# A change to a kernel

A Trainium2 kernel in Tile. Each change is traced through the code before it is run; then its result is given, and at the end why.

## The inputs

From the reference program:

~~~python
kernel_name = 'mk_gnn_preln_d1_gnn_r8_674e66'
~~~

The reference program's inputs, by name, type and shape:

~~~text
x: float32 [6250, 128]
src: int32 [200000]
dst: int32 [200000]
edge_attr_4: float32 [200000, 4]
L0_gnn_t_emb: float32 [512]
L0_gnn_c1_w1: float32 [260, 128]
L0_gnn_c1_b1: float32 [128]
L0_gnn_c1_g: float32 [128]
L0_gnn_c1_bt: float32 [128]
L0_gnn_c1_w2: float32 [128, 128]
L0_gnn_c1_b2: float32 [128]
L0_gnn_c2_w1: float32 [260, 128]
L0_gnn_c2_b1: float32 [128]
L0_gnn_c2_g: float32 [128]
L0_gnn_c2_bt: float32 [128]
L0_gnn_c2_w2: float32 [128, 128]
L0_gnn_c2_b2: float32 [128]
L0_gnn_tm_w: float32 [512, 128]
L0_gnn_tm_b: float32 [128]
L0_gnn_n1_g: float32 [128]
L0_gnn_n1_b: float32 [128]
L0_gnn_n2_g: float32 [128]
L0_gnn_n2_b: float32 [128]
L0_gnn_qw: float32 [128, 128]
L0_gnn_qb: float32 [128]
L0_gnn_kw: float32 [128, 128]
L0_gnn_kb: float32 [128]
L0_gnn_vw: float32 [128, 128]
L0_gnn_vb: float32 [128]
L0_gnn_ew: float32 [4, 8]
L0_gnn_eb: float32 [8]
L0_gnn_ow: float32 [128, 128]
L0_gnn_ob: float32 [128]
L0_gnn_an_g: float32 [128]
L0_gnn_an_b: float32 [128]
~~~

## The kernel

This version passes the check below. Parts that the changes do not touch are left out, as marked.

~~~python
from contextlib import ExitStack
import concourse.bass as bass
import concourse.tile as tile
from concourse import mybir, bass_isa
from concourse.masks import make_identity
from concourse._compat import with_exitstack
FP = mybir.dt.float32
BF = mybir.dt.bfloat16
I32 = mybir.dt.int32
AF = mybir.ActivationFunctionType
ALU = mybir.AluOpType
AX = mybir.AxisListType
# ... lines 13 to 16 left out
PSUM = bass.MemoryType.PSUM
DRAM = bass.MemoryType.DRAM
P = 128
D = 128
H = 8
HD = 16
NT = 1
CH = NT * P
TPC = 8
EPC = TPC * P
# ... lines 27 to 38 stand in the diff
DB = D + H
PITCH = D + 4
VK = H * (HD + 1)
KV = 2 * D
EPS = 1e-5
BIG = 1e30
PAD_DST = 1 << 20
@with_exitstack
def kernel_body(ctx: ExitStack, tc: tile.TileContext, x, src, dst, eat, w, out):
# ... lines 48 to 50 left out
    NCH = -(-EI // TPC)
    EW = NCH * TPC
    NW = -(-N // P)
    FULL = N // P
    TAIL = N - FULL * P
    const = ctx.enter_context(tc.tile_pool(name="const", bufs=1))
    tab = ctx.enter_context(tc.tile_pool(name="tab", bufs=1))
    dram = ctx.enter_context(tc.tile_pool(name="dram", bufs=1, space=DRAM))
    gpc = ctx.enter_context(ExitStack())
    GB = 4
    gp_conv = gpc.enter_context(tc.tile_pool(name="gpc", bufs=GB))
    hpc = gpc.enter_context(tc.tile_pool(name="hpc", bufs=1))
# ... lines 63 to 82 left out
    nc.vector.tensor_scalar(minus_p, iota_p, -1.0, None, ALU.mult)
# ... lines 84 to 88 left out
    def centre(pool, t, n):
        mean = pool.tile([P, 2 * H], FP, name="mean")
        np_ = t.shape[0]
        nc.vector.tensor_reduce(mean[:np_, :n], t.rearrange("p (g c) -> p g c", c=HD), AX.X, ALU.add)
        nc.vector.scalar_tensor_tensor(
            t.rearrange("p (g c) -> p g c", c=HD), mean[:np_, :n, None].to_broadcast([np_, n, HD]),
            -1.0 / HD, t.rearrange("p (g c) -> p g c", c=HD), ALU.mult, ALU.add)
    rows = {}
    def load_row(queue, name):
        v = w[name]
        rows[name] = (const if name in ("ob", "an_g", "an_b") else hpc).tile([P, D], FP, name=f"r_{name}")
        queue.dma_start(
            out=rows[name], in_=bass.AP(tensor=v.tensor, offset=v.offset, ap=[[0, P], [1, D]]))
# ... lines 102 to 108 left out
    T = flat.rearrange("p (w h c) -> p w h c", h=H, c=HD + 1)
# ... lines 110 to 114 left out
    b_d = {i: dram.tile([NW * P, D], FP, name=f"b_d{i}") for i in (1, 2)}
    kv_d = dram.tile([NW * P, KV], FP, name="kv_d")
# ... lines 117 to 154 left out
    with tc.tile_pool(name="node0", bufs=1) as np_, tc.tile_pool(name="prep", bufs=1) as pp, \
            tc.tile_pool(name="rot", bufs=3) as rt, tc.tile_pool(name="rows", bufs=2) as rp, \
            tc.tile_pool(name="ps_t", bufs=3, space=PSUM) as pst, \
            tc.tile_pool(name="ps_o", bufs=4, space=PSUM) as pso:
        A = h0
# ... lines 160 to 198 left out
        for a in range(0, NW, 4):
# ... lines 200 to 212 left out
            tp = pst.tile([P, 4, P], FP, name="tp")
            for i in range(m):
                nc.tensor.transpose(tp[:, i, :], A[:, a + i, :], ident)
            tT = np_.tile([P, 4, P], FP, name=f"tT{a}")
# ... lines 217 to 238 left out
        for a, (m, tT) in keep.items():
            o = pso.tile([P, 4, P], FP, name="o")
            for i in range(m):
                nc.tensor.matmul(o[:, i, :], lhsT=tT[:, i, :], rhs=wab[1][:, :D], start=True, stop=True)
            b = rt.tile([P, 4, D], FP, name="a0")
            nc.scalar.copy(b[:, :m, :], o[:, :m, :])
            last = nc.sync.dma_start(out=by_node(a_d[1], a, m), in_=b[:, :m, :])
        low = pp.tile([P, NCH], FP, name="low")
        nc.vector.tensor_scalar(low, redm[:, 0, :], -1.0, None, ALU.mult)
# ... lines 248 to 251 left out
        def over(t, c):
            return t[:, c, None].to_broadcast([P, c.stop - c.start, TPC])
        def relative(c):
            r, m = by_chunk(rel)[:, c, :], by_chunk(main)[:, c, :]
            nc.vector.tensor_tensor(r, by_chunk(d_f)[:, c, :], over(low, c), ALU.subtract)
            nc.vector.scalar_tensor_tensor(m, r, float(RN), over(good, c), ALU.is_lt, ALU.mult)
            nc.vector.scalar_tensor_tensor(r, r, 1.0, m, ALU.add, ALU.mult)
            nc.vector.tensor_scalar(r, r, 1.0, None, ALU.subtract)
        by_quarter(relative, NCH)
        for k in range(0, EW, 4 * P):
            for _ in to_rows(rel, rel_d, 1.0, pst.tile([P, 4, P], FP, name="tp"),
# ... lines 263 to 276 left out
        by_quarter(lambda a: nc.vector.scalar_tensor_tensor(
            tmp[:, a], tmp[:, a], 1.0, main[:, a], ALU.add, ALU.mult), EW)
# ... lines 279 to 283 left out
    cols = {n: hpc.tile([P, 1], FP, name=f"k_{n}") for n in ("n1_g", "n1_b", "n2_g", "n2_b", "tm_b")}
    squares = {n: (const if n == "ow" else hpc).tile([P, D], FP, name=f"w_{n}") for n in ("c1_w2", "c2_w2", "ow")}
    qkv_t = hpc.tile([P, 3, D], FP, name="qkv_t")
    def spread(i):
        sizes, n = (TAILS[::-1], G) if i == 3 else ([GC] + [1] * 4, GC)
        rest, out = NCH, []
        while rest:
            out.insert(0, min(rest, sizes.pop(0) if sizes else n))
            rest -= out[0]
        return out
    def steps_of(i):
        ends, due, n = {}, {}, 0
        for m in spread(i):
            ends[n + m] = list(range(n, n + m))
            due.setdefault(n + m + (i == 3 or n < NCH - SOON), []).extend(ends[n + m])
# ... lines 299 to 304 left out
            k = -(-len(waiting) // steps)
            todo.append(waiting[:k])
            waiting = waiting[k:]
            left -= k
        return ends, todo
    def plan_batches(i):
        ends, todo = steps_of(i)
# ... lines 312 to 318 stand in the diff
    plans = {1: plan_batches(1), 3: plan_batches(3)}
    plans[2] = plans[1]
    at_i = {i: const.tile([1, max(len(plans[i]), 1)], I32, name=f"at_i{i}") for i in (1, 3)}
    for i in (1, 3):
        plans[i] = plan_batches(i)
    def deferred(dp, ps):
        def tiles(*names):
            return [dp.tile([P, EW], t, name=n) for n, t in names]
        i1, i2, f1, f2 = tiles(("i1", I32), ("i2", I32), ("f1", FP), ("f2", BF))
        def batches():
# ... lines 329 to 335 left out
            nc.vector.memset(zero, float(BN))
            for i in (1, 3):
                p = plans[i]
                if not p:
                    nc.vector.memset(last[i], 0.0)
                    continue
                row = dp.tile([1, NCH], FP, name="brow")
                for j, (_, k) in enumerate(p):
# ... lines 344 to 348 left out
                nc.vector.tensor_copy(last[i], row2[:, n - 1:n])
                nc.vector.tensor_scalar(row[:, :n], row2[:, :n], float(BN), 0.0, ALU.subtract, ALU.max)
                nc.vector.tensor_copy(at_i[i][:, :n], row[:, :n])
                yield
        def to_mend():
            for i in (1, 3):
                t = dp.tile([1, 2], FP, name="mend")
                q = dp.tile([1, 1], I32, name="mend_i")
                nc.vector.tensor_scalar(t[:, 0:1], last[i], -1.0, float(NWD + BN - 1), ALU.mult, ALU.add)
                nc.vector.tensor_copy(q, t[:, 0:1])
                nc.vector.tensor_scalar(q, q, BN.bit_length() - 1, None, ALU.arith_shift_right)
                nc.vector.tensor_copy(t[:, 0:1], q)
                nc.vector.tensor_scalar(t[:, 1:2], most, float(NWD // BN) / NCH, None, ALU.mult)
# ... lines 362 to 365 left out
        last = {i: dp.tile([1, 1], FP, name=f"last{i}") for i in (1, 3)}
# ... lines 367 to 371 left out
        def bank():
            return ps.tile([P, 4, P], FP, name="nd", tag="nd")
        def as_row(t, to):
            for k in range(0, NCH, P):
                n = min(P, NCH - k)
                tp = bank()
                nc.tensor.transpose(tp[:n, 0, :], t[:, k:k + n], ident)
                yield
                col = dp.tile([P, 1], FP, name="col")
                nc.vector.tensor_reduce(col[:n], tp[:n, 0, :], AX.X, ALU.max)
                yield
                tp = bank()
                nc.tensor.transpose(tp[:1, 0, :n], col[:n], ident[:n, :n])
                yield
                nc.vector.tensor_copy(to[:, k:k + n], tp[:1, 0, :n])
                yield
        def in_rows(t, d_):
            for c in range(0, NCH, P):
                n = min(P, NCH - c)
                for a in range(0, TPC, 4):
                    tp = bank()
                    for j in range(4):
                        nc.tensor.transpose(tp[:n, j, :], by_chunk(t)[:, c:c + n, a + j], ident)
# ... lines 395 to 431 left out
        def time():
# ... lines 433 to 441 left out
            tp = bank()
# ... lines 443 to 449 left out
            tp = bank()
# ... lines 451 to 498 left out
        by_quarter(lambda a: nc.vector.scalar_tensor_tensor(
            f1[:, a], f1[:, a], float(N), f1[:, a], ALU.is_lt, ALU.mult), EW)
# ... lines 501 to 508 left out
        nc.vector.scalar_tensor_tensor(row[:, 2, :], row[:, 2, :], 1.0, row[:, 0, :], ALU.add, ALU.mult)
        nc.vector.tensor_copy(trips_i, row[:, 2, :])
        nc.vector.tensor_reduce(most, row[:, 2, :], AX.X, ALU.max)
        nc.vector.tensor_scalar(most, most, 0.5, float(NCH), ALU.is_gt, ALU.mult)
# ... lines 513 to 520 left out
        by_quarter(lambda a: nc.vector.scalar_tensor_tensor(
            f1[:, a], f1[:, a], 1.0, f2[:, a], ALU.add, ALU.mult), EW)
# ... lines 523 to 532 left out
    WHY = "a window of the table, by the prep above"
    def value(t, c, engine, top):
        return nc.values_load(t[0:1, c:c + 1] if isinstance(c, int) else t[0:1, bass.ds(c, 1)],
                              engines=[engine], min_val=0, max_val=top,
                              skip_runtime_bounds_check_because=WHY)
    class Numbers:
        def __init__(self, t, engine, top):
            self.t, self.engine, self.top, self.of = t, engine, top, {}
        def __getitem__(self, c):
            if c not in self.of:
                m = min(4, NCH - c)
                _, got = nc.values_load_multi_w_load_instructions(
                    self.t[0:1, c:c + m], engines=[self.engine], min_val=0, max_val=self.top,
                    skip_runtime_bounds_check_because=WHY)
                self.of = dict(zip(range(c, c + m), got))
            return self.of[c]
    class Chunk:
        oh = pe = v = None
    def by_rows():
        span, first = -(-P // ROWS), LG + 3
        return list(range(first + span, NCH - 1, span)), span
    class Rows:
# ... lines 555 to 560 stand in the diff
            if self.chunks:
                self.list_of(self.chunks[0])
        def list_of(self, c):
            t = self.pool.tile([1, P], I32, name="row_at")
            col = c * TPC + TPC - 1
            nc.sync.dma_start(out=t, in_=src[:, col:col + 1].rearrange("p o -> o p"))
            self.at[c] = t
        def step(self, n):
            if n in self.starts:
                c = self.starts[n]
                self.now = [c, 0, self.pool.tile([P, self.width], FP, name="row_g")]
                self.got[c] = self.now[2]
                j = self.chunks.index(c) + 1
                if j < len(self.chunks):
                    self.list_of(self.chunks[j])
            if self.now:
                c, e, t = self.now
                m = min(ROWS, P - e)
                _, at = nc.values_load_multi_w_load_instructions(
# ... lines 580 to 586 stand in the diff
        def put(self, k):
            if k.c in self.got:
                nc.scalar.copy(k.g[:, TPC - 1, :self.width], self.got.pop(k.c))
    def load_group(c, pools):
        n = min(LG, NCH - c)
        m = min(n * TPC, EI - c * TPC)
        t = pools["ohT"].tile([P, LG, EPC], FP, name="ohT")
        f = t.rearrange("p c e -> p (c e)")
        nc.sync.dma_start(
            out=f[:WN, :m * P],
            in_=rel_d[c * TPC:c * TPC + m, :].rearrange("t p -> (t p)")[None, :].to_broadcast([WN, m * P]))
        nc.sync.dma_start(out=f[WN:KW, :m * P], in_=eat[:, c * EPC:c * EPC + m * P])
        pools[c // LG] = t
    def loads(c, pools, rows_d, ahead):
        k = Chunk()
        k.c = c
        k.nt = min(TPC, EI - c * TPC)
# ... lines 604 to 608 left out
        first = pools["low"][c]
        nc.sync.dma_start(out=k.pk[:RN, :D], in_=rows_d[bass.ds(first, RN), :])
        g = c + (LG if ahead == 1 else 1)
        if g % LG == 0 and g < NCH:
            load_group(g, pools)
        k.ohT = pools[c // LG][:, c % LG, :k.nt * P]
        return k
# ... lines 616 to 621 stand in the diff
            sem = lambda n: [tc.alloc_semaphore(f"{name}_{n}"), 0]
            self.first = [sem(f"f{j}") for j in range(bufs)]
            self.rest = [sem(f"r{t}") for t in range(1, TPC - 1)]
        def mark(self, h, c, t, last):
            key = f"{self.name}_{c}"
            if t == last:
                if t:
                    tc.declare_fence(h.ins, group=key)
                return
            tc.no_tile_sem_insts.add(h.ins.name)
            s = self.rest[t - 1] if t else self.first[c % self.bufs]
            if t and s[1]:
                h.wait_op(s[0], 16 * s[1], "sem-ge")
            h.then_inc(s[0], 16)
            s[1] += 1
            tc.add_to_no_dep_group(key, h.ins)
    def gather(k, g, table_d, ring=None, lone=()):
        behind = None
        n = k.nt - bool(ring and k.c in lone)
        for t in range(n):
            h = nc.gpsimd.indirect_dma_start(
                out=g[:, t, :table_d.shape[1]], out_offset=None, in_=table_d,
                in_offset=bass.IndirectOffsetOnAxis(ap=k.src[:, t:t + 1], axis=0))
            if ring is None:
                continue
            if behind is not None:
                tc.add_manual_dep(
                    h.ins, behind.name,
                    mybir.DependencyInfo(mybir.DependencyClass.NoSync, mybir.DependencyReason.DATA),
                    reason="one ring's order")
            behind = h.ins
            ring.mark(h, k.c, t, n - 1)
        return behind
    def follows(h, behind):
        tc.add_manual_dep(
            h.ins, behind.name,
            mybir.DependencyInfo(mybir.DependencyClass.NoSync, mybir.DependencyReason.DATA),
            reason="behind the gathers")
        return h
    def onehot(k, pools, iota):
        k.oh = pools["oh"].tile([P, TPC, P], FP, name="oh")
        return nc.vector.tensor_tensor(
            k.oh[:, :k.nt, :], iota[:, None, :].to_broadcast([P, k.nt, P]),
            k.dm[:, :, None].to_broadcast([P, k.nt, P]), ALU.is_equal)
    def mend(i, body, pools, batch):
        why = "a count of loops, by the prep above"
        some = nc.values_load(fix_i[i][0:1, 0:1], min_val=0, max_val=1, skip_runtime_bounds_check_because=why)
        with tc.For_i(0, some, 1):
            leftovers(body, pools)
            if NWD:
                n = nc.values_load(fix_i[i][0:1, 1:2], min_val=0, max_val=NWD // BN,
                                   skip_runtime_bounds_check_because=why)
                with tc.For_i(0, n, 1) as r:
                    batch(nc.s_assert_within(NWD - BN - r * BN, 0, NWD - BN, skip_runtime_bounds_check_because=WHY))
    def leftovers(body, pools):
        why = "a count of loops, by the prep above"
        nout = nc.values_load(nout_i[0:1, 0:1], min_val=0, max_val=EI // TPC,
                              skip_runtime_bounds_check_because=why)
        lp = pools["left"]
        def at(c, m):
            return slice(c * m, (c + 1) * m) if isinstance(c, int) else bass.ds(c * m, m)
        def one(c):
# ... lines 684 to 686 left out
            with tc.For_i(0, n, 1) as r:
                k = Chunk()
                k.nt = TPC
                k.ea = lp.tile([KE, EPC], FP, name="l_ea")
# ... lines 691 to 694 left out
                else:
                    k.src = lp.tile([P, TPC], I32, name="l_src")
# ... lines 697 to 714 left out
    def left_rows(k, pools, rows_d, bank):
        lp = pools["left"]
        k.rows = lp.tile([P, DB], FP, name="l_rows")
# ... lines 718 to 721 left out
        for a in range(0, TPC, BN):
            n = min(BN, TPC - a)
            tp = bank()
# ... lines 725 to 727 left out
    def in_order(start):
        last = {}
        for i in nc.cur_bb.bb.instructions[start:]:
            if i.engine in last:
                tc.add_manual_dep(
                    i, last[i.engine].name,
                    mybir.DependencyInfo(mybir.DependencyClass.NoSync, mybir.DependencyReason.DATA),
                    reason="in_order")
            if i.engine in ORDERED:
                last[i.engine] = i
    def pipeline(i, stage, aside=iter(())):
        start = len(nc.cur_bb.bb.instructions)
        ends, todo = steps_of(i)
        starts = {n: j for j, (n, _) in enumerate(plans[i])}
        ahead = stage.ahead
        ks, under_way, said = {}, [], {}
        def go_on(n, those):
            for g in those:
                if said.get(g) == "held" and n + 1 in ends:
                    continue
                said[g] = next(g, STOP)
                if said[g] is STOP:
                    under_way.remove(g)
        for c in range(ahead):
            ks[c] = stage.fetch(c)
            compared(ks[c])
        stage.products(ks[0])
        for n, seconds in enumerate(todo):
            if n + ahead < NCH:
                ks[n + ahead] = stage.fetch(n + ahead)
            stage.rows.step(n)
            if n + 1 < NCH and stage.soon:
                stage.products(ks[n + 1])
            run = [ks[c] for c in ends.get(n, ())]
            stage.root(run)
            early = stage.soon and n > NCH - SOON
# ... lines 764 to 766 left out
            if n + ahead < NCH and stage.soon:
                compared(ks[n + ahead])
            first = (lambda k: lambda: stage.first(k))(ks[n]) if n < NCH else None
            stage.then = [ks[c] for c in (todo[n + 1] if n + 1 < len(todo) else ()) if c in ks]
            if stage.second(run, [ks.pop(c) for c in seconds], first) and first:
                first()
            stage.finish()
            if n + ahead < NCH and not stage.soon:
                compared(ks[n + ahead])
            if n + 1 < NCH and not stage.soon:
                stage.products(ks[n + 1])
            if n < NCH:
                stage.early(ks, n, todo[n + 1])
            if n + 1 < NCH:
                stage.rows.put(ks[n + 1])
            if n in starts:
                for _ in aside:
                    pass
                under_way.append(stage.batch(starts[n]))
# ... lines 786 to 788 left out
            if n < NCH:
                stage.reduce(ks[n])
        stage.flush()
        for g in (*under_way, aside):
            for _ in g:
                pass
        in_order(start)
    class Nodes:
        def __init__(self, pool, bank):
            self.pool, self.bank = pool, bank
        def tile(self, m, tag, **kw):
            return self.pool.tile([P, BN, D], FP, name=f"n_{tag}", tag=tag, **kw)[:, :m, :]
        def in_bank(self, t, m):
            tp = self.bank()
# ... lines 803 to 815 stand in the diff
            for j in range(m):
                nc.tensor.matmul(o[:, j, :], lhsT=tT[:, j, :], rhs=rhs, start=True, stop=True)
            return o[:, :m, :]
        def squares_of(self, A, m):
            sq = self.tile(m, "x")
            nc.scalar.activation(sq, A, AF.Square)
            return sq.rearrange("p w (g c) -> p (w g) c", c=HD)
        def inverse(self, A, m):
            n = m * H
            v = A.rearrange("p w (g c) -> p (w g) c", c=HD)
            nc.vector.tensor_tensor(v, v, self.rs[:, :n, None].to_broadcast([P, n, HD]), ALU.mult)
        def with_row(self, A, m, r, op):
            nc.vector.tensor_tensor(A, A, rows[r][:, None, :].to_broadcast([P, m, D]), op)
        def scaled(self, A, m, g, b):
            self.inverse(A, m)
            self.with_row(A, m, g, ALU.mult)
            self.with_row(A, m, b, ALU.add)
    def rows_of(table_d, w, m):
        at = bass.ds(w * P, m * P) if not isinstance(w, int) else slice(w * P, (w + m) * P)
# ... lines 835 to 841 stand in the diff
            nc.vector.tensor_scalar(c[:, 0, :m], U[:, at, D], 1.0, None, ALU.max)
            nc.vector.tensor_scalar(c[:, 1, :m], U[:, at, D], 1.0, None, ALU.min)
            nc.vector.reciprocal(c[:, 0, :m], c[:, 0, :m])
            nc.vector.tensor_copy(cnt[:, :, at], c[:, :, :m])
        else:
            nc.vector.tensor_copy(c[:, :, :m], cnt[:, :, at])
        st = b.tile(m, "x")
        nc.vector.tensor_tensor(st, U[:, at, :D], c[:, 0, :m, None].to_broadcast([P, m, D]), ALU.mult)
        yield
        tT = b.turned(st, m)
        yield
        o = b.times(tT, m, squares[f"c{i}_w2"])
        yield
        A = b.tile(m, "A")
        for j in range(m):
            nc.vector.scalar_tensor_tensor(
                A[:, j, :], rows[f"c{i}_b2"], c[:, 1, j:j + 1], o[:, j, :], ALU.mult, ALU.add)
        sq = b.squares_of(A, m)
        yield "var"
        nc.vector.tensor_reduce(b.var(), sq, AX.X, ALU.add)
        yield "root"
        if i == 1 or last:
            b.inverse(A, m)
            h0T = b.in_bank(h0[:, at, :], m) if i == 2 else None
# ... lines 866 to 872 stand in the diff
            b.scaled(A, m, f"n{i}_g", f"n{i}_b")
            yield
            nc.scalar.activation(A, A, AF.Silu)
            yield
            nc.vector.tensor_tensor(A, A, h0[:, at, :], ALU.add)
            yield
            for _ in range(idle):
                yield
            nc.sync.dma_start(out=rows_of(h2_d, w, m), in_=A)
            tT = b.turned(A, m, "t")
        yield
        if i == 1:
            ends = ((wab[2][:, D:], None, b_d[2]), (wab[2][:, :D], None, a_d[2]))
        else:
            ends = ((qkv_t[:, 1, :], "kb", kv_d[:, :D]), (qkv_t[:, 2, :], "vb", kv_d[:, D:]),
                    (qkv_t[:, 0, :], "qb", a_d[3]))
# ... lines 889 to 895 stand in the diff
            t = b.tile(m, "o")
            if bias:
                nc.vector.tensor_tensor(t, o, rows[bias][:, None, :].to_broadcast([P, m, D]), ALU.add)
            else:
                nc.scalar.copy(t, o)
                yield
            done = d_, t
        if bias:
            yield
        nc.sync.dma_start(out=rows_of(done[0], w, m), in_=done[1])
        if i == 2 and last:
            nc.sync.dma_start(out=rows_of(h2_d, w, m), in_=b.turned(tT, m))
# ... lines 908 to 920 left out
    def attention_nodes(b, w, m, hx=None):
        at = span(w, m)
        rec = b.pool.tile([P, BN, H], FP, name="n_rec")[:, :m, :]
        nc.vector.tensor_scalar(rec, T[:, at, :, HD], 1e-6, None, ALU.max)
        nc.vector.reciprocal(rec, rec)
        st = b.tile(m, "x")
        nc.vector.tensor_tensor(
            st.rearrange("p w (h c) -> p w h c", c=HD), T[:, at, :, :HD],
            rec[:, :, :, None].to_broadcast([P, m, H, HD]), ALU.mult)
        whole = m if not isinstance(w, int) else min(m, FULL - w)
        rest = hx
        if rest is None:
            hx = residuals(b.pool, w, m, whole)
        yield
        tT = b.turned(st, m)
        yield "held"
        o = b.times(tT, m, squares["ow"])
        yield
        A = b.tile(m, "A")
        nc.vector.tensor_tensor(A, o, rows["ob"][:, None, :].to_broadcast([P, m, D]), ALU.add)
# ... lines 941 to 944 left out
        if rest is not None:
            b.with_row(A, m, "an_g", ALU.mult)
            yield "inverse"
        if rest is None:
# ... lines 949 to 952 left out
        else:
            b.inverse(A, m)
            nc.vector.tensor_tensor(A, A, rest, ALU.add)
# ... lines 956 to 960 left out
    def nodes_of(b, i, w, m, hx=None):
        return attention_nodes(b, w, m, hx) if i == 3 else conv_nodes(b, i, w, m, last=hx is not None)
    def own_root(b, var, n):
        sd = b.pool.tile([P, BN * H], FP, name="n_sd")
        nc.scalar.activation(sd[:, :n], var[:, :n], AF.Sqrt, bias=eps_t, scale=1.0 / HD)
        yield
        b.rs = b.pool.tile([P, BN * H], FP, name="n_rs")
        nc.vector.reciprocal(b.rs[:, :n], sd[:, :n])
    def with_root(b, batch):
        var = b.pool.tile([P, BN * H], FP, name="n_var")
        b.var = lambda: var
        for r in batch:
            yield r
            if r == "root":
                yield from own_root(b, var, BN * H)
    def batch_at_once(b, i, w):
# ... lines 977 to 983 stand in the diff
            going = []
            for a in range(0, n, 3):
                m = min(3, n - a)
                b = Nodes(lp_of(lp, a), lambda: ps.tile([P, BN, D], FP, name="ln_ps"))
                b.var = lambda v=var[:, a * H:(a + m) * H]: v
                b.rs = rs[:, a * H:(a + m) * H]
                going.append(nodes_of(b, i, NWD + a, m, hx if hx is True else hx[:, a:a + m, :]))
            while going:
                still = [(g, r) for g, r in ((g, next(g, StopIteration)) for g in going) if r is not StopIteration]
                if any(r == "root" for _, r in still):
                    nc.scalar.activation(sd, var, AF.Sqrt, bias=eps_t, scale=1.0 / HD)
                if any(r == ("inverse" if i == 3 else "root") for _, r in still):
                    nc.vector.reciprocal(rs, sd)
                going = [g for g, _ in still]
    class lp_of:
        def __init__(self, pool, a):
            self.pool, self.a = pool, a
        def tile(self, shape, dtype, name, tag=None):
            rot = {} if tag not in ("x", "o") else {"bufs": 2}
            return self.pool.tile(shape, dtype, name=f"{name}_{self.a}", tag=f"{tag or name}_{self.a}", **rot)
    def conv(i):
# ... lines 1005 to 1010 left out
        with ExitStack() as es:
            pool = lambda n, b, **kw: es.enter_context(tc.tile_pool(name=f"{n}{i}", bufs=b, **kw))
            pools = {"low": Numbers(lo_i, SP, N - 1), "ohT": pool("ohT", 2), "oh": pool("oh", 2),
                     "ps": pool("ps", 1, space=PSUM)}
            hp, gp, wk, vp = pool("hp", 1), gp_conv, pool("wk", 1), pool("vp", 2)
            ps_ = pools["ps"]
# ... lines 1017 to 1021 left out
            iota, gam, bet = (cps[:, j * D:(j + 1) * D] for j in range(3))
            rs_ps = cps[:, 3 * D:]
            for t, s in ((iota, iota_j), (gam, rows[f"c{i}_g"]), (bet, rows[f"c{i}_bt"])):
                nc.vector.tensor_copy(t, s)
            np_, nd = pool("np", 1), pool("nd", 1, space=PSUM)
            nodes = Nodes(np_of(np_, "A", "o"), lambda: nd.tile([P, BN, D], FP, name="nd", tag="nd"))
            rw = pool("rw", 2)
            side = es.enter_context(ExitStack())
            aside = iter(())
            if i == 1:
                aside = deferred(side.enter_context(tc.tile_pool(name="dp", bufs=1)), nd)
            def over_edges(r, n):
                return r[:, None, :].to_broadcast([P, n, D])
            def hidden(k, terms):
                k.m = ps_.tile([P, TPC, D], FP, name="m", tag="m", bufs=2)
# ... lines 1037 to 1040 left out
            def first(k, var, j):
                n = k.nt
                k.mt = k.h[:, :n, :D]
                nc.vector.tensor_tensor(k.mt, k.m[:, :n], k.g[:, :n], ALU.add)
                sq = wk.tile([P, TPC, D], FP, name="sq")
                nc.scalar.activation(sq[:, :n], k.mt, AF.Square)
                at = j * TPC * H
                return lambda: nc.vector.tensor_reduce(
                    var[:, at:at + n * H], sq[:, :n].rearrange("p t (g c) -> p (t g) c", c=HD), AX.X, ALU.add)
            NV = GC * TPC * H
            def deviations(n, var, also=0):
# ... lines 1052 to 1064 stand in the diff
                    nc.tensor.matmul(k.u[:, 0, :wide], lhsT=k.oh[:, t, :], rhs=k.h[:, t, :wide],
                                     start=(t == 0), stop=(t == k.nt - 1))
            def by_window(k):
                for q in range(2):
                    nc.scalar.activation(k.u[:, 1 + q, :wide], k.u[:, 0, :wide], AF.Copy,
                                         scale=mask[:, q, k.c:k.c + 1])
            def add_late(k):
                s = U[:, bass.ds(wins[k.c], 2), :wide]
                nc.vector.tensor_tensor(s, s, k.u[:, 1:, :wide], ALU.add)
            class Stage:
                ahead, soon = 2, True
                sums, late, roots, next = [], [], False, 0
                var, j, sd = None, 0, None
                def fetch(self, c):
                    k = loads(c, pools, a_d[i], self.ahead)
                    k.g = gp.tile([P, TPC, D], FP, name="g")
                    gather(k, k.g, b_d[i], ring, self.rows.chunks)
# ... lines 1082 to 1087 left out
                def first(self, k):
                    if self.j == 0:
                        self.var = vp.tile([P, NV + BN * H], FP, name="var")
                    k.reduce = first(k, self.var, self.j)
# ... lines 1092 to 1094 left out
                def early(self, ks, n, then):
                    for k in [ks[c] for c in sorted(ks) if c <= n and ks[c].oh is None][:1]:
                        if n == NCH - 1 or k.c <= self.next:
                            onehot(k, pools, iota)
                def root(self, run):
                    if run:
                        n = sum(k.nt for k in run) * H
                        self.sd = deviations(n, self.var, NV + BN * H - n if self.roots else 0)
                        self.j = 0
                def second(self, run, ks, first):
                    if run and ks and run[0].c <= ks[-1].c:
                        self.inverse(run)
                        run = []
                    for k in ks:
# ... lines 1109 to 1120 stand in the diff
                            self.late.append(self.sums.pop())
                        self.sums.append(k)
                    self.inverse(run)
                    return True
                def inverse(self, run):
                    if run:
                        n = sum(k.nt for k in run) * H
                        nc.vector.reciprocal(rs_ps[:, :n], self.sd[:, :n])
                        for j, k in enumerate(run):
                            k.rs = rs_ps[:, j * TPC * H:(j * TPC + k.nt) * H]
                        if self.roots:
                            nodes.rs = np_.tile([P, BN * H], FP, name="n_rs")
                            nc.vector.reciprocal(nodes.rs, self.sd[:, NV:])
                        self.roots = False
# ... lines 1135 to 1141 stand in the diff
                    for k in self.late:
                        add_late(k)
                    by_window(self.sums[0])
                    add_late(self.sums[0])
            stage = Stage()
            stage.rows = Rows(rw, b_d[i], D)
            nodes.var = lambda: stage.var[:, NV:]
            pipeline(i, stage, aside)
            side.close()
            pools["left"] = pool("left", 1)
            wcl = pools["left"].tile([KE, D], FP, name="wcl")
            nc.sync.dma_start(out=wcl, in_=wc_d[i])
            def left(k):
                left_rows(k, pools, a_d[i], nodes.bank)
                k.g = gp.tile([P, TPC, D], FP, name="g")
                gather(k, k.g, b_d[i])
                k.h = hs[0]
                hidden(k, [(k.ohf.rearrange("p t e -> p (t e)"), k.rows[:, :D]), (k.ea, wcl)])
                var = vp.tile([P, NV + BN * H], FP, name="var")
                first(k, var, 0)()
                nc.vector.reciprocal(rs_ps[:, :TPC * H], deviations(TPC * H, var)[:, :TPC * H])
                k.rs = rs_ps[:, :TPC * H]
                normed(k)
                summed(k)
                s = U[:, bass.ds(k.win, 1), :wide].rearrange("p o c -> p (o c)")
                nc.vector.tensor_tensor(s, s, k.u[:, 0, :wide], ALU.add)
            mend(1, left, pools, lambda w: batch_at_once(nodes, i, w))
        last_nodes(i)
    class np_of:
        def __init__(self, pool, *two):
            self.pool, self.two = pool, two
        def tile(self, shape, dtype, name, tag=None):
            rot = {} if tag not in self.two else {"bufs": 2}
            return self.pool.tile(shape, dtype, name=name, tag=tag or name, **rot)
# ... lines 1176 to 1182 left out
    fin = ctx.enter_context(tc.tile_pool(name="fin", bufs=1))
    with ExitStack() as es:
        pool = lambda n, b, **kw: es.enter_context(tc.tile_pool(name=f"{n}a", bufs=b, **kw))
        pools = {"low": Numbers(lo_i, SP, N - 1), "oh": pool("oh", 2), "ps": pool("ps", 1, space=PSUM)}
# ... lines 1187 to 1189 left out
        ps_ = pools["ps"]
# ... lines 1191 to 1202 left out
        nodes = Nodes(np_of(pool("np", 1)), bank)
        TB = 3
# ... lines 1205 to 1212 left out
        def banks_of(nt):
            full, rest = divmod(nt, TB)
            return [(slice(0, full), TB)] * (full > 0) + [(slice(full, full + 1), rest)] * (rest > 0)
        def logits(k, lg):
            ebs = wk.tile([P, TPC, H], FP, name="ebs")
            parts = []
            for b, n in banks_of(k.nt):
# ... lines 1220 to 1223 left out
                nc.vector.tensor_tensor(kk, qe[:, :, :, :D], kk, ALU.mult)
# ... lines 1225 to 1238 left out
        def maxima(run, lg, nb, bp):
# ... lines 1240 to 1261 left out
            nc.vector.tensor_tensor(
                wl[:, :nt, :n, :], rm[:, :nt, :n, :], e3[:, :nt, :, None].to_broadcast([P, nt, n, H]), ALU.mult)
            for j, k in enumerate(run):
                k.pe, k.wl = pe[:, :k.nt, j, :], wl[:, :k.nt, j, :]
        def heads(k):
            return k.v[:, :, :VK].rearrange("p t (h c) -> p t h c", c=HD + 1)
        def columns(k):
            k.v = vp.tile([P, TPC, VK + H + 1], FP, name="v", bufs=2)
            nc.scalar.copy(heads(k)[:, :k.nt, :, HD], k.pe)
        def weighted(k):
            v4 = heads(k)
            nc.vector.tensor_tensor(
                v4[:, :k.nt, :, :HD], k.g[:, :k.nt, D:].rearrange("p t (h c) -> p t h c", c=HD),
                k.pe[:, :, :, None].to_broadcast([P, k.nt, H, HD]), ALU.mult)
        def sums(k, wide):
# ... lines 1277 to 1291 left out
        def add(k, tt, n):
            tt = tt.rearrange("p q (h c) -> p q h c", c=HD + 1)
            nc.vector.tensor_tensor(tt, tt, k.al[:, :, :, None].to_broadcast([P, n, H, HD + 1]), ALU.mult)
            up = k.u[:, UP:UP + n * VK].rearrange("p (q h c) -> p q h c", h=H, c=HD + 1)
            u = k.u[:, :VK].rearrange("p (h c) -> p h c", c=HD + 1)
            for q in range(n):
                nc.vector.tensor_tensor(
                    up[:, q], u, k.be[:, q, :, None].to_broadcast([P, H, HD + 1]), ALU.mult)
            nc.vector.tensor_tensor(tt, tt, up, ALU.add)
        t3 = flat.rearrange("p (w c) -> p w c", c=VK)
        def merge_late(k):
            pres = k.u[:, VK + H:VK + H + 1]
            nm = wk.tile([P, 2], FP, name="nm")
            nc.vector.scalar_tensor_tensor(
                nm, pres.to_broadcast([P, 2]), BIG, nm2[:, :, k.c], ALU.mult, ALU.add)
            cm = wk.tile([P, 2, H], FP, name="cm")
            nc.vector.tensor_tensor(
                cm, k.u[:, None, VK:VK + H].to_broadcast([P, 2, H]), nm[:, :, None].to_broadcast([P, 2, H]), ALU.add)
            merge(k, M[:, bass.ds(k.win, 2), :], None, cm, 2)
        def add_late(k):
            add(k, t3[:, bass.ds(k.win, 2), :], 2)
        def onehot_by_act(k):
            k.oh = pools["oh"].tile([P, TPC, P], FP, name="oh")
            for t in range(k.nt):
                nc.scalar.activation(k.oh[:, t, :], iota_j, AF.Square, bias=k.dm[:, t:t + 1], scale=-1.0)
            nc.scalar.activation(k.oh[:, :k.nt, :], k.oh[:, :k.nt, :], AF.Relu, bias=1.0, scale=-1.0)
        def onehot_by_pool(k, behind):
            k.oh = pools["oh"].tile([P, TPC, P], FP, name="oh")
            for t in range(k.nt):
                follows(nc.gpsimd.tensor_scalar(
                    k.oh[:, t, :], iota_j, k.dm[:, t:t + 1], None, ALU.is_equal), behind)
        class Stage:
            ahead, soon = 2, False
            sums, late, nb = [], [], None
            lg, j = None, 0
            def __init__(self, bp):
                self.bp = bp
                self.rows = Rows(rw, kv_d, KV)
                self.runs = list(steps_of(3)[0].values())
                self.nb = load_runs(self.runs.pop(0), bp)
            def fetch(self, c):
                k = loads(c, pools, a_d[3], self.ahead)
                k.g = gp.tile([P, TPC, KV], FP, name="g")
                self.behind = gather(k, k.g, kv_d, ring, self.rows.chunks)
                return k
            def products(self, k):
                products(k, [(k.ohT[:KW], k.pk[:KW])])
            def first(self, k):
# ... lines 1340 to 1347 left out
            def early(self, ks, n, then):
                k = ks.get(self.done + 1)
                if k is not None and k.pe is not None:
                    self.columns(k)
                for c in then[:2]:
                    if n + self.ahead >= NCH - 1:
                        onehot_by_pool(ks[c], self.behind)
                    elif c >= NCH - BY_ACT:
                        onehot_by_act(ks[c])
            def root(self, run):
                if self.nb is None and self.runs:
                    self.nb = load_runs(self.runs.pop(0), self.bp)
            def second(self, run, ks, first):
# ... lines 1361 to 1364 left out
                for n, k in enumerate(ks):
                    mine = pieces if n == len(ks) - 1 else iter(())
                    next(mine, None)
                    if k.oh is None:
                        onehot(k, pools, iota_of(k))
                    if self.sums:
                        self.sums[0].win = wins[self.sums[0].c]
                    next(mine, None)
                    if self.late:
                        add_late(self.late.pop(0))
                    if k.c > self.done:
                        self.values(k)
                    sums(k, VK + H + 1)
                    next(mine, None)
                    self.values_ahead(ks[n + 1:] or self.then)
                    if self.sums:
                        merge_late(self.sums[0])
                        self.late.append(self.sums.pop())
                    self.sums.append(k)
# ... lines 1384 to 1386 left out
            def columns(self, k):
                if k.v is None:
                    columns(k)
                    nc.scalar.copy(k.v[:, :k.nt, VK:VK + H], k.wl)
                    nc.scalar.copy(k.v[:, :k.nt, VK + H], ef[:, k.c * TPC:k.c * TPC + k.nt])
# ... lines 1392 to 1395 left out
            def values_ahead(self, ks):
                for k in ks[:1]:
                    if k.pe is not None and k.c > self.done:
                        self.values(k)
            def finish(self):
                for _ in self.pieces:
                    pass
                self.values_ahead(self.then)
            def batch(self, j):
                w = nc.values_load(at_i[3][0:1, j:j + 1], engines=[DVE, SP], min_val=0,
                                   max_val=max(NWD - BN, 0), skip_runtime_bounds_check_because=WHY)
                return with_root(nodes, attention_nodes(nodes, w, BN))
# ... lines 1408 to 1413 left out
        with tc.tile_pool(name="bpa", bufs=1) as bp, tc.tile_pool(name="rwa", bufs=2) as rw, \
                tc.tile_pool(name="ohTa", bufs=2) as pools["ohT"]:
            stage = Stage(bp)
# ... lines 1417 to 1426 left out
        def left(k):
            lp = pools["left"]
# ... lines 1429 to 1466 left out
def kernel(**inputs):
# ... lines 1468 to 1472 left out
    chunks = -(-n_edges // CH)
# ... lines 1474 to 1492 left out
~~~

## The check

Each version is built for the chip and then run in the instruction-level simulator with its race detector on. The run must end, and the outputs must be finite and agree with the reference within bounds. A version can fail by a data race, a semaphore race, a deadlock, NaN or inf, wrong values, a read of memory that it has not written, or a refusal by the build. The simulator fills memory that was never written with NaN and refuses most reads of bytes that still belong to an earlier tile. Tile gives a tile its slot at its first write; tiles of one tag take their slots in the order in which the code first writes them, while other ready work may be reordered; a deadlock over slots is found when the kernel is built. The race detector takes semaphore waits and drains, with what follows from them, as order. Queue order serves between TensorE's matmuls and transposes, except in the row-tile case below; on another engine it does not order a compute instruction's write after an earlier compute instruction's read, whatever the distance. It also counts as data races, when nothing orders them, two engines on one PSUM bank and 32-partition quadrant, reads included; two matmuls from different row tiles of one tiling mode into one bank and quadrant; and two Pool instructions in which different Q7 cores both read or both write the same 16 partitions, the cores being counted from each operand's start partition. A wait on an engine's compute instruction covers its earlier compute instructions. Most reads of SBUF or PSUM bytes last written under another tensor's name are refused, padding included.

## Change 1, to the kernel above

~~~diff
--- before.py
+++ after.py
@@ -27,12 +27,13 @@
 G = 8
 GC = 2
 BN = 4
+BELOW = 12632
 LG = 2
 WN = 96
 RN = 92
 SOON = 24
 TAILS = [6, 5, 4, 3]
-ROWS = 12
+ROWS = 16
 BY_ACT = 26
 KE = 5
 KW = WN + KE
@@ -312,7 +313,7 @@
         out, done = [], 0
         for n, now in enumerate(todo):
             done += len(now)
-            if n % 8 == (4 if i == 3 else 1) and n > (40 if i == 3 else 80) and n + 6 < NCH \
+            if n % 8 == (4 if i == 3 else 5) and n > (40 if i == 3 else 80) and n + (6 if i == 3 else 10) < NCH \
                     and (i == 3 or n + 5 in ends):
                 out.append((n, max(done - 3, 0)))
         return out if NWD else []
@@ -555,6 +556,7 @@
         def __init__(self, pool, table_d, width):
             self.pool, self.table_d, self.width = pool, table_d, width
             self.chunks, self.span = by_rows()
+            self.behind = None
             self.starts = {c - 2 - self.span: c for c in self.chunks}
             self.now, self.got = None, {}
             self.at = {}
@@ -580,7 +582,11 @@
                     self.at[c][0:1, e:e + m], engines=[SP], min_val=0, max_val=N - 1,
                     skip_runtime_bounds_check_because="a source node")
                 for j, a in enumerate(at):
-                    nc.sync.dma_start(out=t[e + j:e + j + 1, :], in_=self.table_d[bass.ds(a, 1), :self.width])
+                    h = nc.sync.dma_start(out=t[e + j:e + j + 1, :], in_=self.table_d[bass.ds(a, 1), :self.width])
+                    if self.behind is not None:
+                        follows(h, self.behind)
+                    self.behind = h.ins
+                    row_ring.mark(h, f"rows_{self.width}_{id(self)}_{c}_{e}", j, m - 1)
                 self.now[1] = e + m
                 if e + m == P:
                     self.now = None
@@ -616,6 +622,28 @@
     def compared(k):
         nc.scalar.activation(k.ohT[:WN, :], k.ohT[:WN, :], AF.Square, bias=minus_p[:WN])
         nc.scalar.activation(k.ohT[:WN, :], k.ohT[:WN, :], AF.Relu, bias=1.0, scale=-4.0)
+    class RowRing:
+        def __init__(self):
+            self.first = [tc.alloc_semaphore(f"rows_f{j}") for j in range(-(-P // ROWS))]
+            self.rest = [[tc.alloc_semaphore(f"rows_r{j}"), 0] for j in range(1, ROWS - 1)]
+            self.n = 0
+        def mark(self, h, key, j, last):
+            if j == last:
+                if j:
+                    tc.declare_fence(h.ins, group=key)
+                return
+            tc.no_tile_sem_insts.add(h.ins.name)
+            if j == 0:
+                h.then_inc(self.first[self.n % len(self.first)], 16)
+                self.n += 1
+            else:
+                s = self.rest[j - 1]
+                if s[1]:
+                    h.wait_op(s[0], 16 * s[1], "sem-ge")
+                h.then_inc(s[0], 16)
+                s[1] += 1
+            tc.add_to_no_dep_group(key, h.ins)
+    row_ring = RowRing()
     class Ring:
         def __init__(self, name, bufs):
             self.name, self.bufs = name, bufs
@@ -803,13 +831,14 @@
             for j in range(m):
                 nc.tensor.transpose(tp[:, j, :], t[:, j, :], ident)
             return tp[:, :m, :]
-        def turned(self, t, m, tag="x", silu=None):
+        def turned(self, t, m, tag="x"):
             tp = self.in_bank(t, m)
             out = self.tile(m, tag)
-            if silu:
-                nc.scalar.activation(out, tp, AF.Silu, bias=cols[f"{silu}_b"], scale=cols[f"{silu}_g"])
-            else:
-                nc.scalar.copy(out, tp)
+            nc.scalar.copy(out, tp)
+            return out
+        def silu_of(self, tp, m, n):
+            out = self.tile(m, "t")
+            nc.scalar.activation(out, tp, AF.Silu, bias=cols[f"{n}_b"], scale=cols[f"{n}_g"])
             return out
         def times(self, tT, m, rhs):
             o = self.bank()
@@ -835,7 +864,7 @@
         return table_d[at, :].rearrange("(w p) c -> p w c", p=P)
     def span(w, m):
         return bass.ds(w, m) if not isinstance(w, int) else slice(w, w + m)
-    def conv_nodes(b, i, w, m, idle=0, last=False):
+    def conv_nodes(b, i, w, m, idle=0, last=False, fine=0):
         at = span(w, m)
         c = b.pool.tile([P, 2, BN], FP, name="n_c")
         if i == 1:
@@ -866,7 +895,10 @@
             yield
             for _ in range(idle + 2 * (idle > 0)):
                 yield
-            tT = b.turned(A, m, "t", silu=f"n{i}")
+            tp = b.in_bank(A, m)
+            if fine > 0:
+                yield
+            tT = b.silu_of(tp, m, f"n{i}")
             if i == 2:
                 nc.vector.tensor_tensor(tT, tT, h0T, ALU.add)
         else:
@@ -889,7 +921,7 @@
         done = None
         for rhs, bias, d_ in ends:
             o = b.times(tT, m, rhs)
-            if bias:
+            if bias or fine > 1:
                 yield
             if done:
                 nc.sync.dma_start(out=rows_of(done[0], w, m), in_=done[1])
@@ -977,7 +1009,11 @@
         for _ in with_root(b, nodes_of(b, i, w, BN)):
             pass
     def last_nodes(i, hx=True):
-        with tc.tile_pool(name="lastn", bufs=1) as lp, tc.tile_pool(name="lastp", bufs=6, space=PSUM) as ps:
+        with ExitStack() as es:
+            if i == 2:
+                es.enter_context(tc.tile_pool(name="below", bufs=1)).tile([P, BELOW], FP, name="below")
+            lp = es.enter_context(tc.tile_pool(name="lastn", bufs=1))
+            ps = es.enter_context(tc.tile_pool(name="lastp", bufs=6, space=PSUM))
             n = NW - NWD
             var, sd, rs = (lp.tile([P, n * H], FP, name=f"ln_{t}") for t in ("var", "sd", "rs"))
             nc.scalar.activation(sd[:, :1], eps_t, AF.Sqrt)
@@ -1052,13 +1088,17 @@
                 sd = vp.tile([P, NV + BN * H], FP, name="sd")
                 nc.scalar.activation(sd[:, :n + also], var[:, :n + also], AF.Sqrt, bias=eps_t, scale=1.0 / HD)
                 return sd
-            def normed(k):
-                nc.vector.tensor_tensor(
-                    k.mt.rearrange("p t (g c) -> p t g c", c=HD), k.mt.rearrange("p t (g c) -> p t g c", c=HD),
-                    k.rs.rearrange("p (t g) -> p t g", g=H)[:, :, :, None].to_broadcast([P, k.nt, H, HD]), ALU.mult)
-                nc.vector.tensor_tensor(k.mt, k.mt, over_edges(gam, k.nt), ALU.mult)
-                nc.vector.tensor_tensor(k.mt, k.mt, over_edges(bet, k.nt), ALU.add)
-                nc.scalar.activation(k.mt, k.mt, AF.Silu)
+            def normed(k, by=TPC):
+                for a in range(0, k.nt, by):
+                    n = min(by, k.nt - a)
+                    mt = k.mt[:, a:a + n]
+                    m4 = mt.rearrange("p t (g c) -> p t g c", c=HD)
+                    nc.vector.tensor_tensor(
+                        m4, m4, k.rs.rearrange("p (t g) -> p t g", g=H)[:, a:a + n, :, None].to_broadcast(
+                            [P, n, H, HD]), ALU.mult)
+                    nc.vector.tensor_tensor(mt, mt, over_edges(gam, n), ALU.mult)
+                    nc.vector.tensor_tensor(mt, mt, over_edges(bet, n), ALU.add)
+                    nc.scalar.activation(mt, mt, AF.Silu)
             def summed(k):
                 k.u = ps_.tile([P, 3, PITCH], FP, name="u", tag="u", bufs=2)
                 for t in range(k.nt):
@@ -1109,12 +1149,12 @@
                         self.next = k.c + 1
                         if k.oh is None:
                             onehot(k, pools, iota)
-                        if k.c >= NCH - SOON and self.sums:
+                        if NCH - SOON <= k.c < NCH - 1 and self.sums:
                             by_window(self.sums[0])
                             self.late.append(self.sums.pop())
                         if self.late:
                             add_late(self.late.pop(0))
-                        normed(k)
+                        normed(k, TPC // 2 if k.c == NCH - 2 else TPC)
                         summed(k)
                         if self.sums:
                             by_window(self.sums[0])
@@ -1135,7 +1175,8 @@
                 def batch(self, j):
                     w = nc.values_load(at_i[1][0:1, j:j + 1], engines=[DVE, SP], min_val=0,
                                        max_val=max(NWD - BN, 0), skip_runtime_bounds_check_because=WHY)
-                    for r in conv_nodes(nodes, i, w, BN, idle=4 if j + 1 < len(plans[i]) else 0):
+                    for r in conv_nodes(nodes, i, w, BN, idle=4 if j + (3 if i == 1 else 1) < len(plans[i]) else 0,
+                                        fine=(j + 3 - len(plans[i])) * (i == 1)):
                         self.roots |= r == "root"
                         yield r
                 def flush(self):
~~~

### Trace

1. The hunks, in order.
- Constants: `BELOW = 12632` is new, and `ROWS` goes from 12 to 16.
- `plan_batches`: conv batches start at `n % 8 == 5` and stop 10 steps before `NCH`.
- `Rows.__init__`: adds `self.behind`.
- `Rows.step`: the row DMAs into `row_g` are chained by NoSync edges and passed to `row_ring.mark`.
- `RowRing`: new semaphores `rows_f*` and `rows_r*`, one object for all three stages.
- `turned` loses its Silu; `silu_of` takes it, still with tag `"t"`.
- `conv_nodes`: adds `fine`, with extra yields while an `nd` bank is live.
- `last_nodes`: an unwritten SBUF tile `below` when `i == 2`.
- `normed`: optionally split in halves.
- `second`: the early `by_window` is skipped for the last chunk, and chunk `NCH - 2` is normed in halves.
- `batch`: new `idle` and `fine`.

2. Shapes for `ROWS = 16`. `span = ceil(128/16) = 8` and `first = LG + 3 = 5`, so the chunks are 13, 21, 29 and so on. Starts are `c - 2 - 8`: 3, 11, 19. Chunk 13 loads on steps 3 to 10 with `e = 0, 16, ..., 112`. `m = min(16, 128 - e)` is always 16, and `self.now` clears at step 10, just before the start at 11. `put(ks[n + 1])` reads the tile at `n = 12`, after the last group is traced. With `rw` at `bufs=2`, two `row_g` tiles are live at most. Each step now loads 16 SP registers instead of 12; the register budget cannot be formed from the printed lines.

3. Semaphore count. `first` has 8 entries and `rest` has `range(1, 15)`, which is 14, so 22 are new. The index `rest[j - 1]` runs over `j = 1..14`, that is 0 to 13, and `j = 15` is the fence. The indices fit. The Trainium skill, "Trainium Kernel Development and Optimization", gives 256 semaphores per core; the number already in use is in lines left out.

4. The `rest` semaphores. Group 0, `j = 1`: no wait, `rows_r1` goes to 16. Group 1, `j = 1`: waits for 16, then increments to 32. Group g waits for `16 * g`. Could different increments meet that wait? Only g DMAs have been issued on that semaphore, each after its predecessor's full count, so one DMA is in flight per semaphore. The counter `s[1]` persists over the three stages, and `Rows.step` is traced in static code outside the `For_i` loops of `mend`. Within a stage the chain `follows(h, self.behind)` keeps trace order on SP, so no wait stands ahead of an increment of that stage that it needs. Each wait has one meaning and can likely be met.

5. The `first` semaphores. `j == 0` runs `h.then_inc(self.first[self.n % 8], 16)`, and `RowRing` has no wait on them. Group 8 increments `rows_f0` to 32. Is that a race with a wait? No printed line waits on `first`, so there is no value that mixed increments could meet. Has group 0's increment landed by then? Group 8 writes the other `row_g` slot, so the slot release does not order it; step 6 gives the only route.

6. Who tells the reader that rows 0 to 14 of a group have landed? The reader is `nc.scalar.copy(k.g[:, TPC - 1, :self.width], self.got.pop(k.c))`, over all 128 partitions. Fifteen DMAs of each group are in `tc.no_tile_sem_insts`, so Tile puts no semaphore on them. The sixteenth carries `tc.declare_fence(h.ins, group=key)`, with the same key as `add_to_no_dep_group`, unique per object, `c` and `e`. The copy therefore waits on eight fence DMAs. For groups with a successor, rows `j = 1..14` are also waited on by the next group's DMAs. That does not hold for row `j = 0` of any group, nor for rows 1 to 14 of group `e = 112` when it is the last group of a stage. Those rest on the fence's completion implying theirs.

7. Does the fence's completion imply it? The Trainium skill, "DMA: Bandwidth & Descriptors", says the semaphore increment is a strongly ordered write that lands after every earlier write of the same SDMA engine, and warns that completion is not FIFO across DMAs that use different engine counts. So the fence's engines must include those of every member. In `gather` every member is a 128-partition SWDGE transfer in which all 16 engines post. Here every member has the same shape: `t[e + j:e + j + 1, :]` from `table_d[bass.ds(a, 1), :width]`, one row of 128 or 256 fp32. The same page says k follows from the access pattern's dims and that HWDGE uses the lowest-numbered k engines. Equal shapes give equal k and the same engines, on the one SP queue row, in the order fixed by `follows`. Each engine's increment for the fence lands after its writes for rows 0 to 14. On the hardware rule the read is covered. How the builder and race detector account for a fence on the SP queue is not printed.

8. Slot reuse of `row_g`. The third tile takes the first tile's slot after the ScalarE copy releases it. Its first writer is `j = 0, e = 0`; any wait sits on the SP sequencer, before issue, and later rows are issued behind it. The rows write disjoint partitions. `no_tile_sem_insts` concerns the increment, since `Ring.mark` supplies its own `then_inc` in its place. The write after the read is ordered by that wait.

9. The split at `in_bank` and `silu_of`. Operands, bias and scale are unchanged. `fine` is `(j + 3 - len) * (i == 1)`: 2 for the last batch, 1 for the one before, 0 or negative earlier, and 0 for `i == 2`. With `fine > 0` the single `nd` bank stays live across a yield. Who else asks for it? `aside` is drained before the first batch starts, so only another batch could. Batches start at least 8 steps apart, and the last three now have `idle = 0`. The number of `go_on` calls per step is in lines left out. The batch has 12 yields with `fine = 2`, and the schedule moved its limit to `n + 10 < NCH` for it; the holding pattern matches the earlier yields after `times`, where the same generator frees the bank next.

10. The `"root"` handshake. The condition `n + 5 in ends` stays. With `GC = 2` the ends away from the tail share one parity, so `n % 8 == 5` has the parity of `n % 8 == 1`. The tail singles cover the last 4 chunks, beyond `n + 5 < NCH - 5`. The yields before `"root"` are unchanged, so `nodes.rs` is written at the same relative step. Windows that the batches leave go to `mend`, whose count comes from `last[i]`.

11. `below` is 12632 × 4 = 50528 bytes per partition and is never written or read. Slots are given at first write, so no access touches it; at most it shifts `lastn` upward after the conv pools have closed. The total cannot be formed from the printed lines.

12. `normed` by 4. Chunk `NCH - 2` has `nt = 8`: `a = 0, 4`, with `rs[:, a:a + 4]` matching `mt[:, a:a + 4]`. The arithmetic is the same.

13. The last chunk. `self.sums[0]` (chunk `NCH - 2`) stays; `late` was emptied on the previous trip. `summed` takes the second `u` slot, the trailing block runs `by_window` and moves `NCH - 2` to `late`, and `flush` adds both. Two `u` tiles are live against `bufs=2`, and every chunk is added once.

14. Weighing. No printed line gives a certain fault. The riskiest new access is the ScalarE copy of `row_g` against unsemaphored row DMAs; `tc.declare_fence(h.ins, group=key)`, with equal shapes on one ordered queue, closes it. Lesser risks are SP registers, space for `below`, and bank overlap between batches. The forecast is a pass.

Verdict before the run: it passes the check (chance of passing: 66 in 100).

### Result

The version failed with a semaphore race.

~~~text
SemaphoreRace: Pool (I-127376) clears semaphore 100:rows_f0 from 1104 to 0 but is not ordered after these increments of it, which may then land after it:
  SP (I-1012) (incremented it to 16)
  SP (I-1998) (incremented it to 32)
  SP (I-3003) (incremented it to 48)
  SP (I-3968) (incremented it to 64)
  SP (I-4916) (incremented it to 80)
  SP (I-5867) (incremented it to 96)
  SP (I-6819) (incremented it to 112)
  SP (I-7763) (incremented it to 128)
~~~

## Trying a fix

Pool's clear of `rows_f0` is unordered after SP's listed increments to 16, 32, up to 128. With `ROWS = 16` a tile has eight groups, so `self.first[self.n % len(self.first)]` gives `rows_f0` to each tile's `e = 0` group; 1104 / 16 is 69 increments. The line `h.then_inc(self.first[...], 16)` has no waiter. Steps 5 to 7 left it to the fence, which was issued without awaiting its group; the message shows that this does not order the clear. The last group's `rest` increments have no waiter either. A repair must count every member before the fence is issued. One semaphore per group, totalled over rows 0 to 14 and awaited by the fence, does so for both kinds, and covers the data too.

~~~diff
--- before.py
+++ after.py
@@ -625,22 +625,17 @@
     class RowRing:
         def __init__(self):
-            self.first = [tc.alloc_semaphore(f"rows_f{j}") for j in range(-(-P // ROWS))]
-            self.rest = [[tc.alloc_semaphore(f"rows_r{j}"), 0] for j in range(1, ROWS - 1)]
+            self.sems = [[tc.alloc_semaphore(f"rows_s{j}"), 0] for j in range(ROWS)]
             self.n = 0
         def mark(self, h, key, j, last):
+            s = self.sems[self.n % len(self.sems)]
             if j == last:
                 if j:
+                    h.wait_op(s[0], s[1], "sem-ge")
                     tc.declare_fence(h.ins, group=key)
+                self.n += 1
                 return
             tc.no_tile_sem_insts.add(h.ins.name)
-            if j == 0:
-                h.then_inc(self.first[self.n % len(self.first)], 16)
-                self.n += 1
-            else:
-                s = self.rest[j - 1]
-                if s[1]:
-                    h.wait_op(s[0], 16 * s[1], "sem-ge")
-                h.then_inc(s[0], 16)
-                s[1] += 1
+            h.then_inc(s[0], 16)
+            s[1] += 16
             tc.add_to_no_dep_group(key, h.ins)
     row_ring = RowRing()
~~~

Each fence waits for all fifteen members, issued ahead of it on SP. Later increments follow that wait, so every increment precedes the clear. Sixteen semaphores replace 22; 552 groups give at most 35 × 240 = 8400, below the 8832 that a `rest` semaphore would have reached. The risk is that the fence, which also carries Tile's semaphore, may not take a further wait. The `nd` banks could still hide a fault, but the message came from the final clear. Chance of passing: 76 in 100.

The patched version passed the check.

The pass bears out the cause: with SP's wait on each group's full total, the clear is no longer refused. It is a real wait, but gives up overlap between a group's fence and rows; the patch also drops the waits of `rest` between the rows of successive groups. "A repair must count every member before the fence is issued" is too strong: a wait by the `row_g` reader would do. "One semaphore per group" is sixteen in rotation. The patched version was not run on a chip.

## Why change 1 failed

The rule comes from the message: a clear of a semaphore must be ordered after every earlier increment of it. Before the change the row DMAs had no hand-allocated semaphore and stood outside `tc.no_tile_sem_insts`, so Tile tracked each one.

`Ring.mark` has the same unwaited `first` and passes. Its members are SWDGE gathers on Pool's queue, which likely lets the fence cover them; the builder's rule is not printed.

Chip harm is unsettled, not run: the Trainium skill, "DMA: Bandwidth & Descriptors", has an increment land after earlier writes of its engine, which may order these, while the message grants no such order.

The trace in hindsight. Step 5 found the fault's line and closed it too narrowly: "No printed line waits on `first`, so there is no value that mixed increments could meet." It tested only waits. A semaphore race also includes a clear unordered with an increment, and such an increment had no wait of its own.

Step 7 then argued "On the hardware rule the read is covered" and conceded that the fence's accounting on SP "is not printed", yet step 14 treated `tc.declare_fence(h.ins, group=key)` as closing the risk. The check names semaphore waits and drains as order. The difference between `nc.gpsimd.indirect_dma_start` in `gather` and `nc.sync.dma_start` in `Rows.step` showed the pattern moving to a new queue, so step 6's list of rows with no waiter should have ranked as the leading fault. That list was also too short: the copy waits on its own chunk's fences, which are issued before the next chunk's group 0, so rows 1 to 14 of group `e = 112` lack a waiter ahead of the copy in every chunk, not only at the end of a stage. In the patched version each fence waits for its own rows.

Two side steps were false without changing their conclusions. Step 10 put the tail singles on the last 4 chunks, but `out.insert(0, ...)` places the first size, `GC`, last, so the singles are the four chunks before the final pair. Step 13 said that `late` was emptied on the previous trip; by the printed lines it still holds chunk `NCH - 3`, which the last trip's `add_late` adds. The counts in steps 2 to 4 recount correctly.

To carry over. When a change gives DMAs hand-allocated semaphores outside Tile's own, check that every earlier increment of each semaphore is ordered before the semaphore's clear. A wait for the final total, itself ordered before the clear, is one way to do so. A fence pattern that passes for Pool-queue gathers is not thereby accepted for SP-queue DMAs.
